# A change to a kernel

A Trainium2 kernel in raw Bass. Each change is traced through the code before it is run; then its result is given, and at the end why.

## The inputs

From the reference program:

~~~python
kernel_name = 'mk_decoder_preln_d2_seqx_r8_f8f5ca'
~~~

The reference program's inputs, by name, type and shape:

~~~text
x: float32 [8, 256, 256]
ctx_2048: float32 [8, 64, 256]
mask_BxS2_ff1: float32 [8, 64]
mask_BxS2_bk0: bool [8, 64]
L0_attn_w_qkv: float32 [256, 6144]
L0_attn_w_o: float32 [2048, 256]
L0_xattn_Wq: float32 [256, 256]
L0_xattn_bq: float32 [256]
L0_xattn_Wk: float32 [256, 256]
L0_xattn_bk: float32 [256]
L0_xattn_Wv: float32 [256, 256]
L0_xattn_bv: float32 [256]
L0_xattn_Wqf: float32 [64, 16]
L0_xattn_Wkf: float32 [64, 16]
L0_xattn_Wo: float32 [256, 256]
L0_xattn_bo: float32 [256]
L0_ffn_weight1: bfloat16 [704, 256]
L0_ffn_weight2: bfloat16 [704, 256]
L0_ffn_weight3: bfloat16 [256, 704]
L1_xattn_norm_w: float32 [256]
L1_xattn_wq: float32 [256, 256]
L1_xattn_wk: float32 [256, 256]
L1_xattn_wv: float32 [256, 256]
L1_xattn_wo: float32 [256, 256]
L1_xattn_wg: float32 [256, 256]
L1_ffn_c_fc: float32 [256, 1024]
L1_ffn_c_proj: float32 [256, 1024]
~~~

## The kernel

This version passes the check below. Parts that the changes do not touch are left out, as marked.

~~~python
from contextlib import ExitStack
import numpy as np
import concourse.bass as bass
from concourse import mybir
F32 = mybir.dt.float32
F16 = mybir.dt.float16
BF16 = mybir.dt.bfloat16
I32 = mybir.dt.int32
ALU = mybir.AluOpType
ACT = mybir.ActivationFunctionType
AX = mybir.AxisListType
RMAX = bass.bass_isa.ReduceOp.max
RADD = bass.bass_isa.ReduceOp.add
P = 128
B, S, D = 8, 256, 256
KT = D // P
ST = S // P
NT = B * ST
H, DH = 16, 128
M = 64
XH, XD = 16, 16
FD = 64
FF = 704
FFT = (FF + P - 1) // P
RB = 88
FR = FF // RB
F2 = 1024
F2T = F2 // P
SPLIT_TOP = 64.0
# ... lines 30 to 35 stand in the diff
SUB_POOL, N_POOL = False, False
XN_DVE = ("mem", "ter")
def _bf16(x):
# ... lines 39 to 54 left out
def attention_part(nc, g, block):
    ctx = ExitStack()
    sb = lambda n, s, d=F32: ctx.enter_context(nc.sbuf_tensor(n, s, d))
    sem = g.sem
    STEPS = H * NP
    TP = NT // NP
# ... lines 61 to 66 left out
    BLK = 64
# ... lines 68 to 70 left out
    CHUNK = -(-(2 * SUPER + KT * R3) // ROUNDS)
# ... lines 72 to 85 left out
    xn = sb("xn", [P, 2, D])
    stats = sb("ln_stats", [P, NT, 6])
    mv = sb("ln_mean_var", [P, NT, 2])
    rstd = sb("ln_rstd", [P, NT])
# ... lines 90 to 117 left out
    tall = sb("ternary_all", [P, 2])
    trec = sb("ternary_rec", [P, 2])
    table = sb("nf4_table", [P, COLS], BF16)
# ... lines 121 to 126 stand in the diff
    cabs = sb("nf4_centered_max", [RB, 3])
    rec3 = sb("nf4_rec3", [RB, 3])
    qf = sb("nf4_qf", [RB, 3], BF16)
    rqf = sb("nf4_rqf", [RB, 3])
    qs = sb("nf4_q", [RB, 3, SUPER], BF16)
    qr = sb("nf4_q_rounded", [RB, 3, SUPER])
    rep = sb("nf4_rep", [RB, 3, SUPER], BF16)
# ... lines 134 to 136 left out
    part = [sb("nf4_part0", [P, CHUNK * BLK], BF16), sb("nf4_part1", [P, CHUNK * BLK], BF16)]
# ... lines 138 to 196 left out
    cleared = sem("cleared")
    v1_ones = sem("v1_ones")
# ... lines 199 to 204 stand in the diff
    lv = sem("nf4_level_step")
    w3d_ready = sem("nf4_w3_ordered_ready")
# ... lines 207 to 238 left out
    def _(sp):
# ... lines 240 to 266 left out
        for n, a in enumerate(("w1_d", "w2_d")):
            sp.dma_start(table[0:RB, n * SUPER * BLK:(n + 1) * SUPER * BLK], flat(g.dram[a])).then_inc(loads_n, 16)
# ... lines 269 to 275 left out
        sp.dma_start(g.scratch[0].rearrange("(r c) -> r c", r=RB), s1[:, 2, :]).then_inc(rep_out, 16)
        sp.dma_start(g.scratch[1].rearrange("(r c) -> r c", r=RB), rep[:, 2, :]).then_inc(rep_out, 16)
# ... lines 278 to 291 left out
    def _(pool):
        def absmax_all(u):
            nc.gpsimd.partition_all_reduce(amall[:, u, :], amax[:, u, :], P, RMAX).then_inc(amall_ready, 1)
        def weights_lo(u):
            nc.gpsimd.tensor_tensor(wlo[:, u], wst[:, u], whi[:, u], ALU.subtract).then_inc(wlo_ready, 1)
        for n, m in enumerate((g.ident, g.identb, g.identh)):
# ... lines 298 to 302 left out
        nc.gpsimd.memset(vaug[:, :, :, :, :], 0.0).then_inc(cleared, 1)
        nc.gpsimd.memset(g.v1[:, :, :, :, :], 0.0).then_inc(cleared, 1)
# ... lines 305 to 310 stand in the diff
            if a:
                pool.wait_ge(v1_ones, 1)
# ... lines 313 to 316 left out
        nc.gpsimd.tensor_tensor(rstd[:, :], rstd[:, :], g.neg_half[:, 0:NT], ALU.pow).then_inc(rstd_ready, 1)
# ... lines 318 to 321 left out
        def step(i, c, h, nth, r):
# ... lines 323 to 327 left out
            if runs(i, 1):
# ... lines 329 to 332 left out
                nc.gpsimd.tensor_tensor(probl[:, s1_.par], prob[:, s1_.par], probh[:, s1_.par],
                                        ALU.subtract).then_inc(expl_ready, 1)
            if preps(i, c, 0):
                pool.wait_ge(amax_ready, h + 2)
# ... lines 337 to 344 stand in the diff
        run(pool, step)
    @block.scalar
    def _(act):
        def split_hi(u, h):
            for s in range(4):
                last = nc.scalar.activation(wst[:, u, s, :], wst[:, u, s, :], ACT.Copy, scale=wsc[:, u, s:s + 1])
            last.then_inc(wscaled, 1)
            act.wait_ge(wscaled, h + 1)
            nc.scalar.activation(whi[:, u], wst[:, u], ACT.Copy).then_inc(whi_ready, 1)
        def value_out_hi(u):
            nc.scalar.activation(mhi[:, u].rearrange("p k d -> p (k d)"), m_ps, ACT.Copy,
                                 scale=1.0 / SPLIT_TOP).then_inc(mhi_ready, 1)
        def token_half(t):
            act.wait_ge(xnt_full, t + 1)
            nc.scalar.activation(xnh[:, :, t * P:(t + 1) * P],
                                 qk_ps[t % 2][:, 0:KT * P].rearrange("p (k n) -> p k n", k=KT),
                                 ACT.Copy).then_inc(xnh_ready, 1)
# ... lines 362 to 365 left out
        for m in range(KT):
            act.wait_ge(k1_full, m + 1)
            nc.scalar.activation(g.k1t[:, m, :], bank[6 + m], ACT.Copy).then_inc(k1_ready, 1)
        for t in range(NT):
            token_half(t)
            if t % 4 == 1:
                q = t // 4
                act.wait_ge(v1_full, q + 1)
                for a in range(2):
                    rows = slice(a * M, (a + 1) * M)
# ... lines 376 to 379 left out
            if t % 4 == 3:
                q = t // 4
                act.wait_ge(kv_full, q + 1)
                for a in range(2):
                    rows, cols = slice(a * FD, (a + 1) * FD), slice(a * (XD + 1), (a + 1) * (XD + 1))
# ... lines 385 to 430 left out
        for q in range(2):
            act.wait_ge(wt_full, 5 + q)
            for k in range(3 * q, 3 * q + 3):
                rows = min(P, FF - k * P)
# ... lines 435 to 438 left out
    def _(dve):
# ... lines 440 to 475 left out
        for a in range(2):
            rows = slice(a * M, (a + 1) * M)
            nc.vector.memset(vaug[rows, :, a, :, XD:XD + 1], 1.0).then_inc(vaug_ready, 1)
            for p in range(NP):
                nc.vector.tensor_tensor(vaug[rows, p, a, :, 0:XD],
                                        bank[4 + p // 2][rows, p % 2 * D:(p % 2 + 1) * D].rearrange("p (h e) -> p h e", e=XD),
                                        bv0[rows, :].rearrange("p (h e) -> p h e", e=XD), ALU.add).then_inc(vaug_ready, 1)
# ... lines 483 to 485 left out
        def normalise(t):
            if t >= 2:
                dve.wait_ge(xnt_full, t - 1)
            nc.vector.tensor_scalar(xn[:, t % 2, :], g.X[:, t, :], mv[:, t, 0:1], rstd[:, t:t + 1],
                                    ALU.subtract, ALU.mult).then_inc(xn_ready, 1)
        def xn_lo(t):
            dve.wait_ge(xnh_ready, t + 1)
            nc.vector.tensor_tensor(xnl[:, :, t * P:(t + 1) * P],
                                    qk_ps[t % 2][:, 0:KT * P].rearrange("p (k n) -> p k n", k=KT),
                                    xnh[:, :, t * P:(t + 1) * P], ALU.subtract).then_inc(xnl_ready, 1)
# ... lines 496 to 513 left out
        def block_scales():
            dve.wait_ge(loads_n, 64)
            nc.vector.tensor_reduce(s1[:, 0:2, :], table[0:RB, 0:W12].rearrange("p (n b w) -> p n b w", n=2, w=BLK), AX.X,
                                    ALU.max, apply_absolute_value=True)
            chain(nc.vector.tensor_reduce(s1[:, 2, :], w3f[:, :].rearrange("p (b w) -> p b w", w=BLK), AX.X, ALU.max,
                                          apply_absolute_value=True))
# ... lines 520 to 525 stand in the diff
            dve.wait_ge(nall_ready, 1)
            chain(nc.vector.tensor_scalar(mean[:, :], sall[:, :], 1.0 / NBLK, None, ALU.mult))
            after_chain()
            chain(nc.vector.tensor_tensor(cen[:, :, :], s1[:, :, :], wide(mean), ALU.subtract))
            after_chain()
            chain(nc.vector.tensor_reduce(cabs[:, :], cen[:, :, :], AX.X, ALU.max, apply_absolute_value=True))
            after_chain()
            chain(nc.vector.reciprocal(rec3[:, :], cabs[:, :]))
# ... lines 534 to 550 left out
        def level_part(r, k):
            cols = table[:, bass.ds(r * (CHUNK * BLK), CHUNK * BLK)]
            by_block = lambda ap: ap.rearrange("p (b w) -> p b w", w=BLK)
            scale = lambda t: t[:, bass.ds(r * CHUNK, CHUNK)].unsqueeze(2).broadcast_to([P, CHUNK, BLK])
# ... lines 555 to 557 left out
            if k == 0:
                nc.vector.tensor_tensor(by_block(cols), by_block(cols), scale(divide), ALU.mult).then_inc(lv, 1)
# ... lines 560 to 581 left out
        def step(i, c, h, nth, r):
# ... lines 583 to 616 left out
            if runs(i, 2):
                dve.wait_ge(cs_full, i - 1)
                nc.vector.tensor_reduce(csraw[:, :], cs_ps[:, 0:2 * TP].rearrange("p (t a) -> p t a", a=2), AX.X,
                                        ALU.add).then_inc(csraw_ready, 1)
# ... lines 621 to 643 left out
            if i == 2:
                dve.wait_ge(rep_in, 32)
                nc.vector.reciprocal(divide[:, 2 * SUPER:2 * SUPER + KT * R3], s13[:, :]).then_inc(divide3, 1)
# ... lines 647 to 653 left out
            if i == TERNARY + 2:
                dve.wait_ge(tall_ready, 1)
                nc.vector.tensor_scalar(g.tscale[:, :], tall[:, :], 1.0 / (D * F2), 1e-5, ALU.mult,
                                        ALU.max).then_inc(tern, 1)
                dve.wait_ge(tern, 1)
                nc.vector.reciprocal(trec[:, :], g.tscale[:, :]).then_inc(tern, 1)
                nc.vector.tensor_scalar(g.tscale255[:, :], g.tscale[:, 1:2], 1.0 / 255.0, None, ALU.mult)
                dve.wait_ge(loads, 16 * LOADS)
                nc.vector.tensor_copy(g.maskf[:, :, :], maski[:, :].rearrange("p (b m) -> p b m", m=M)).then_inc(mask_ready, 1)
                dve.wait_ge(mask_ready, 1)
# ... lines 664 to 669 stand in the diff
                    nc.vector.tensor_copy(w3d[:, k, :, :], table[:, W12 + k * FF:W12 + (k + 1) * FF]
                                          .rearrange("p (r c) -> p c r", c=FR)).then_inc(w3d_ready, 1)
# ... lines 672 to 678 left out
    def _(pe):
# ... lines 680 to 748 left out
        def step(i, c, h, nth, r):
# ... lines 750 to 777 left out
            if runs(i, 2):
# ... lines 779 to 782 left out
                for b in range(2):
                    for t in range(ST):
                        rows = slice((TP * s2.p + b * ST + t) * P, (TP * s2.p + b * ST + t + 1) * P)
# ... lines 786 to 816 left out
        for q in range(2):
            for k in range(3 * q, 3 * q + 3):
                rows = min(P, FF - k * P)
# ... lines 820 to 825 left out
def streams_part(nc, g, block):
    ctx = ExitStack()
    R = range(STREAMS)
    sb = lambda n, sh, d=F32: [ctx.enter_context(nc.sbuf_tensor(f"{n}_{s}", sh, d)) for s in R]
    sem = g.sem
    ROUNDS = B // STREAMS
    HK = XH // KT
    xs = sb("x_stream", [P, ST, D])
    xn = sb("xn_stream", [P, ST, D])
    xt = sb("xt_stream", [P, KT, S])
    ot = sb("ot_stream", [P, KT, S])
    qt = sb("qt_stream", [P, KT, S])
    gate = sb("gate_stream", [P, ST, D])
    big = sb("big_stream", [P, 2048])
    mid = sb("mid_stream", [P, 1024])
    st6 = sb("stats_stream", [P, ST, 6])
    mv = sb("mv_stream", [P, ST, 2])
    rstd = sb("rstd_stream", [P, ST])
    shift = sb("shift_stream", [P, ST])
    den = sb("den_stream", [P, ST, XH])
    small = sb("small_stream", [P, 16])
    PA = [g.PS[:, 2 * s, :] for s in R]
    PB = [g.PS[:, 2 * s + 1, :] for s in R]
    tiles = lambda ap: ap.rearrange("p (t n) -> p t n", t=2)
    xh = [xt[s][:, 0, :].bitcast(F16).rearrange("p (k n) -> p k n", k=KT) for s in R]
# ... lines 851 to 856 stand in the diff
    kbd = [big[s][:, 1024:2048].rearrange("p (k h m) -> p k h m", k=KT, h=HK) for s in R]
    pt = [mid[s][:, :] for s in R]
    hid = [big[s][:, 0:F2] for s in R]
# ... lines 860 to 867 stand in the diff
    lin_q_full, lin_q = sem("lin_q_full"), sem("lin_q")
    lin_f_full, lin_f = [sem(f"lin_f_full{j}") for j in range(4)], [sem(f"lin_f{j}") for j in range(4)]
# ... lines 870 to 876 stand in the diff
    mem_q_full, mem_q, mem_g_full, mem_g, mem_kbd = (sem(f"mem_{k}") for k in ("q_full", "q", "g_full", "g", "kbd"))
    two = lambda k: [sem(f"mem_{k}{t}") for t in range(ST)]
    mem_s_full, mem_s, mem_max, mem_sub, mem_exp, mem_rden = (
        two(k) for k in ("s_full", "s", "max", "sub", "exp", "rden"))
    mem_pt_full, mem_pt, mem_o_full, mem_o = (two(k) for k in ("pt_full", "pt", "o_full", "o"))
# ... lines 882 to 890 stand in the diff
    norm_stages = lambda name: [f"{name}_{k}" for k in NORM]
    stages = ["copy"] + norm_stages("lin")
    stages += ["lin_q", "lin_qt", "lin_f0", "lin_f1", "lin_f2", "lin_f3", "lin_f4", "lin_o", "lin_den", "lin_rden",
               "lin_on", "lin_ot", "lin_ote", "lin_out", "lin_add"]
    stages += norm_stages("ffn") + [f"ffn_{m}" for m in range(2 * FFT + 3)] + ["ffn_out", "ffn_add"]
# ... lines 896 to 905 left out
    def in_turns(stage):
        for slot in range(len(stages) + LAG * (STREAMS - 1)):
            for s in R:
                if 0 <= slot - LAG * s < len(stages):
                    name = stages[slot - LAG * s]
                    layer, _, part = name.partition("_")
# ... lines 912 to 914 left out
    def tile_numbers(eng, it):
        return [eng.snap(it * FFT + (m + 1)) for m in range(FFT)]
    def subtract_max(eng, e, s, t, n):
        eng.wait_ge(mem_max[t], n[s])
        rows = prob[s].rearrange("p (h m) -> p h m", m=M)
        e.tensor_tensor(rows, rows, den[s][:, t, :].unsqueeze(2).broadcast_to([P, XH, M]), ALU.subtract).then_inc(mem_sub[t], 1)
    norms = {"lin": lin, "ffn": ffn, "fat": fat, "mem": mem, "ter": ter}
    tile_of = lambda layer: int(layer[3:])
    @block.sync
    def _(sp):
        for s in R:
            sp.sem_inc(out_free[s], 16)
        with sp.Fori(0, ROUNDS) as it:
            n = numbers(sp, it)
            for s in R:
                sp.wait_ge(ter["added"], n[s])
                sp.dma_start(g.out_tiles[:, bass.ds((it * STREAMS + s) * ST, ST), :], xs[s][:, :, :]).then_inc(
                    out_free[s], 16)
        for s in R:
            sp.wait_ge(out_free[s], 16 * (ROUNDS + 1))
    @block.gpsimd
# ... lines 936 to 941 stand in the diff
                    pool.wait_ge(ln["veps"], n[s])
                    nc.gpsimd.tensor_tensor(rstd[s][:, :], rstd[s][:, :], g.neg_half[:, 0:ST], ALU.pow).then_inc(
                        ln["powed"], 1)
                    pool.wait_ge(ln["powed"], n[s])
                    nc.gpsimd.tensor_tensor(shift[s][:, :], shift[s][:, :], rstd[s][:, :], ALU.mult).then_inc(
                        ln["rstd"], 1)
                elif part == "sub" and SUB_POOL:
                    subtract_max(pool, nc.gpsimd, s, tile_of(layer), n)
                elif part == "n" and N_POOL:
                    t = tile_of(layer)
# ... lines 952 to 957 stand in the diff
                        bias_added, 1)
            in_turns(stage)
    @block.scalar
    def _(act):
        with act.Fori(0, ROUNDS) as it:
            n = numbers(act, it)
            nm = tile_numbers(act, it)
            def stage(s, name, layer, part):
                if part == "xn" and layer not in XN_DVE:
                    ln = norms[layer]
                    act.wait_ge(ln["rstd"], n[s])
# ... lines 969 to 971 left out
                    last.then_inc(ln["xn"], 1)
                elif part == "xt":
                    ln = norms[layer]
                    act.wait_ge(ln["xt_full"], n[s])
                    if layer in ("lin", "fat"):
                        nc.scalar.activation(xt[s][:, :, :], tiles(PA[s]), ACT.Copy).then_inc(ln["xt_ready"], 1)
                    elif layer == "mem":
                        for k in range(KT):
                            last = nc.scalar.activation(xt[s][:, k, :], tiles(PA[s])[:, k, :], ACT.Copy,
                                                        scale=g.normw[:, k:k + 1])
                        last.then_inc(mem["xt_ready"], 1)
                    else:
                        nc.scalar.activation(xh[s], tiles(PA[s]), ACT.Copy).then_inc(ffn_hi if layer == "ffn" else ter_hi, 1)
                elif name == "lin_qt":
                    act.wait_ge(lin_q_full, n[s])
                    for m in range(KT):
                        last = nc.scalar.activation(qt[s][:, m, :], tiles(PB[s])[:, m, :], ACT.Identity,
                                                    bias=g.bq0[:, m:m + 1])
                    last.then_inc(lin_q, 1)
                elif name in ("lin_f1", "lin_f3"):
                    j = 0 if name == "lin_f1" else 2
                    act.wait_ge(lin_f_full[j], n[s])
                    nc.scalar.activation(qp[s][:, 2 * j:2 * j + 2, :], tiles(PA[s]), ACT.Relu).then_inc(lin_f[j], 1)
                elif name == "lin_ote":
                    act.wait_ge(lin_ot_full, n[s])
                    nc.scalar.activation(ot[s][:, :, :], tiles(PA[s]), ACT.Copy).then_inc(lin_ot, 1)
                elif layer == "ffn" and part.isdigit() and tile_at(int(part) - 1) is not None:
                    m = tile_at(int(part) - 1)
                    rows = min(P, FF - m * P)
# ... lines 1001 to 1006 stand in the diff
                        last = nc.scalar.activation(att[s][:, t, :], tiles(PB[s])[:, t, :], ACT.Exp,
                                                    bias=small[s][:, t:t + 1], accum_out=small[s][:, 2 + t:3 + t])
                    last.then_inc(fat_exp, 1)
                elif name == "fat_pte":
                    act.wait_ge(fat_pt_full, n[s])
                    nc.scalar.activation(attt[s], tiles(PA[s]), ACT.Copy).then_inc(fat_pt, 1)
                elif name == "mem_g":
                    act.wait_ge(mem_q_full, n[s])
                    nc.scalar.activation(qt[s][:, :, :], tiles(PB[s]), ACT.Copy).then_inc(mem_q, 1)
                elif name == "mem_ge":
                    act.wait_ge(mem_g_full, n[s])
                    nc.scalar.activation(gate[s][:, :, :], tiles(PA[s]), ACT.Tanh, scale=0.5).then_inc(mem_g, 1)
# ... lines 1019 to 1022 left out
                elif part == "pte":
                    t = tile_of(layer)
                    act.wait_ge(mem_pt_full[t], n[s])
                    nc.scalar.activation(pt[s], g.PS[:, 2 * s:2 * s + 2, :].rearrange("p b n -> p (b n)"),
                                         ACT.Copy).then_inc(mem_pt[t], 1)
                elif name == "mem_ote":
                    act.wait_ge(mem_ot_full, n[s])
                    nc.scalar.activation(ot[s][:, :, :], tiles(PB[s]), ACT.Copy).then_inc(mem_ot, 1)
                elif part == "m0":
                    t = tile_of(layer)
                    act.wait_ge(ter_max[t], n[s])
                    nc.scalar.activation(hid[s], g.PS[:, 2 * s:2 * s + 2, :].rearrange("p b n -> p (b n)"), ACT.Relu,
                                         scale=g.tscale[:, 0:1]).then_inc(ter_relu[t], 1)
                elif part == "c0":
                    t = tile_of(layer)
                    act.wait_ge(ter_relu[t], n[s])
                    nc.scalar.activation(hid[s], hid[s], ACT.Square).then_inc(ter_sq[t], 1)
                elif part == "nte":
                    t = tile_of(layer)
                    act.wait_ge(ter_nt_full[t], n[s])
                    nc.scalar.activation(numt[s], PA[s].bitcast(F16), ACT.Copy).then_inc(ter_nt[t], 1)
            in_turns(stage)
    @block.vector
    def _(dve):
# ... lines 1047 to 1049 left out
        with_sums = lambda bank: bank[:, 0:XH * (XD + 1)].rearrange("p (h c) -> p h c", c=XD + 1)
        before = {"lin": x_copied, "ffn": lin["added"], "fat": ffn["added"], "mem": fat["added"], "ter": mem["added"]}
        with dve.Fori(0, ROUNDS) as it:
# ... lines 1053 to 1072 stand in the diff
                                                ALU.add).then_inc(ln["veps"], 1)
                    else:
                        nc.vector.tensor_scalar(rstd[s][:, :], mv[s][:, :, 1], LN_EPS, None, ALU.add).then_inc(
                            ln["veps"], 1)
                elif part == "xn" and layer in XN_DVE:
                    dve.wait_ge(ln["rstd"], n[s])
                    for t in range(ST):
                        last = nc.vector.tensor_scalar(xn[s][:, t, :], xs[s][:, t, :], mv[s][:, t, 0:1],
                                                       rstd[s][:, t:t + 1], ALU.subtract, ALU.mult)
                    last.then_inc(ln["xn"], 1)
                elif part == "lo" and layer in ("ffn", "ter"):
                    dve.wait_ge(ffn_hi if layer == "ffn" else ter_hi, n[s])
                    nc.vector.tensor_tensor(xl[s], tiles(PA[s]), xh[s], ALU.subtract).then_inc(ln["xt_ready"], 1)
            def add_bank(s, full, bank, layer):
                dve.wait_ge(full, n[s])
                nc.vector.tensor_tensor(xs[s][:, :, :], xs[s][:, :, :], tiles(bank[s]), ALU.add).then_inc(
                    norms[layer]["added"], 1)
            def stage(s, name, layer, part):
                if part in NORM:
                    norm_stage(s, layer, part)
                elif name == "copy":
                    dve.wait_ge(out_free[s], it * 16 + 16)
                    dve.sem_inc(turn, 1)
                    nc.vector.tensor_copy(xs[s][:, :, :], g.X[:, bass.ds((it * STREAMS + s) * ST, ST), :]).then_inc(x_copied, 1)
                elif name in ("lin_f2", "lin_f4"):
                    j = 1 if name == "lin_f2" else 3
                    dve.wait_ge(lin_f_full[j], n[s])
                    nc.vector.tensor_scalar(qp[s][:, 2 * j:2 * j + 2, :], tiles(PB[s]), 0.0, None, ALU.max).then_inc(
# ... lines 1101 to 1106 left out
                elif name == "lin_rden":
                    dve.wait_ge(lin_den, n[s])
                    nc.vector.reciprocal(den[s][:, :, :], den[s][:, :, :]).then_inc(lin_rden, 1)
                elif name == "lin_on":
                    dve.wait_ge(lin_rden, n[s])
                    for t, bank in enumerate((PA[s], PB[s])):
                        last = nc.vector.tensor_tensor(heads(xn[s][:, t, :]), with_sums(bank)[:, :, 0:XD],
                                                       spread(den[s][:, t, :]), ALU.mult)
                    last.then_inc(lin_o, 1)
                elif name == "lin_add":
                    dve.wait_ge(bias_added, n[s])
                    add_bank(s, lin_out, PB, "lin")
                elif layer == "ffn" and part.isdigit():
                    m = tile_at(int(part) - 3)
# ... lines 1121 to 1127 stand in the diff
                    if m is not None:
                        rows = min(P, FF - m * P)
                        dve.wait_ge(ffn_tanh[s], nm[m])
                        nc.vector.scalar_tensor_tensor(out=ht[s][0:rows, m, :], in0=ht[s][0:rows, m, :], scalar=1.0,
# ... lines 1132 to 1138 stand in the diff
                elif name == "fat_rsum":
                    dve.wait_ge(fat_exp, n[s])
                    nc.vector.reciprocal(small[s][:, 2:4], small[s][:, 2:4]).then_inc(fat_rsum, 1)
                elif name == "fat_p":
                    dve.wait_ge(fat_rsum, n[s])
                    for t in range(KT):
                        last = nc.vector.tensor_scalar(att[s][:, t, :], att[s][:, t, :], small[s][:, 2 + t:3 + t], None,
# ... lines 1146 to 1155 left out
                elif name == "mem_go":
                    dve.wait_ge(mem_out, n[s])
                    nc.vector.scalar_tensor_tensor(out=gate[s][:, :, :], in0=gate[s][:, :, :], scalar=1.0, in1=tiles(PA[s]),
                                                   op0=ALU.add, op1=ALU.mult).then_inc(mem_go, 1)
                elif name == "mem_add":
                    dve.wait_ge(mem_go, n[s])
                    nc.vector.scalar_tensor_tensor(out=xs[s][:, :, :], in0=gate[s][:, :, :], scalar=0.5, in1=xs[s][:, :, :],
                                                   op0=ALU.mult, op1=ALU.add).then_inc(mem["added"], 1)
# ... lines 1164 to 1168 left out
            def memory_stage(s, t, part):
# ... lines 1170 to 1180 left out
                elif part == "max":
                    dve.wait_ge(mem_s[t], n[s])
                    nc.vector.tensor_reduce(den[s][:, t, :], by_head(s), AX.X, ALU.max).then_inc(mem_max[t], 1)
                elif part == "rd":
                    dve.wait_ge(mem_o_full[t], n[s])
                    nc.vector.reciprocal(den[s][:, t, :], with_sums(PA[s])[:, :, XD]).then_inc(mem_rden[t], 1)
                elif part == "on":
                    dve.wait_ge(mem_rden[t], n[s])
                    nc.vector.scalar_tensor_tensor(out=heads(xn[s][:, t, :]), in0=with_sums(PA[s])[:, :, 0:XD],
                                                   scalar=anykey[s], in1=spread(den[s][:, t, :]),
                                                   op0=ALU.mult, op1=ALU.mult).then_inc(mem_o[t], 1)
            def ternary_stage(s, t, part):
                if part == "max":
                    dve.wait_ge(ter_h_full[t], n[s])
                    nc.vector.tensor_reduce(small[s][:, 4:5], g.PS[:, 2 * s:2 * s + 2, :], AX.XY, ALU.max).then_inc(
                        ter_max[t], 1)
# ... lines 1197 to 1224 stand in the diff
                                                          op0=ALU.mult, op1=ALU.add)
                    last.then_inc(ter["added"] if t == ST - 1 else ter_first_added, 1)
            in_turns(stage)
    @block.tensor
    def _(pe):
# ... lines 1230 to 1247 left out
        with pe.Fori(0, ROUNDS) as it:
            n = numbers(pe, it)
            nm = tile_numbers(pe, it)
            def stage(s, name, layer, part):
                if part == "turn":
                    pe.wait_ge(norms[layer]["xn"], n[s])
                    turn_xn(PA, s).then_inc(norms[layer]["xt_full"], 1)
                elif name == "lin_q":
                    pe.wait_ge(lin["xt_ready"], n[s])
                    features_first(PB[s], g.wq0, xt[s]).then_inc(lin_q_full, 1)
# ... lines 1258 to 1275 left out
                elif name == "lin_ot":
                    pe.wait_ge(lin_o, n[s])
                    turn_xn(PA, s).then_inc(lin_ot_full, 1)
                elif name == "lin_out":
                    pe.wait_ge(lin_ot, n[s])
                    tokens_first(PB[s], ot[s], g.wo0).then_inc(lin_out, 1)
                elif layer == "ffn" and part.isdigit():
# ... lines 1283 to 1285 left out
                    rows = min(P, FF - m * P)
                    if m < 2:
                        pe.wait_ge(ffn["xt_ready"], n[s])
                    else:
                        pe.wait_ge(ffn_h[s], nm[m - 2])
                    bank = (PB, PA)[m % 2][s]
                    for w in range(2):
                        for k in range(KT):
                            for half, x in enumerate((xh[s], xl[s])):
                                last = nc.tensor.matmul(bank[0:rows, w * S:(w + 1) * S],
                                                        g.w12t[:, w, k, m * P:m * P + rows], x[:, k, :],
# ... lines 1297 to 1308 stand in the diff
                        for t in range(ST):
                            last = nc.tensor.matmul(tiles(PB[s])[:, i, :], xn[s][:, t, i * P:(i + 1) * P], xn[s][:, t, :],
                                                    start=t == 0, stop=t == ST - 1)
                    last.then_inc(fat_e_full, 1)
                elif name == "fat_pt":
                    pe.wait_ge(fat["xt_ready"], n[s])
# ... lines 1315 to 1320 left out
                elif name == "fat_out":
                    pe.wait_ge(fat_pt, n[s])
                    tokens_first(PB[s], xt[s], attt[s]).then_inc(fat_out, 1)
                elif name == "mem_q":
                    pe.wait_ge(mem["xt_ready"], n[s])
                    features_first(PB[s], g.wq1, xt[s]).then_inc(mem_q_full, 1)
                elif name == "mem_g":
                    tokens_first(PA[s], xt[s], g.wg1).then_inc(mem_g_full, 1)
                elif name == "mem_ot":
                    pe.wait_ge(mem_o[1], n[s])
                    turn_xn(PB, s).then_inc(mem_ot_full, 1)
                elif name == "mem_out":
                    pe.wait_ge(mem_ot, n[s])
                    tokens_first(PA[s], ot[s], g.wo1).then_inc(mem_out, 1)
# ... lines 1335 to 1363 left out
            def ternary_stage(s, t, part):
# ... lines 1365 to 1377 left out
                elif part == "nt":
                    pe.wait_ge(ter_n[t], n[s])
# ... lines 1380 to 1382 left out
                    last.then_inc(ter_nt_full[t], 1)
                elif part == "out":
                    pe.wait_ge(ter_nt[t], n[s])
# ... lines 1386 to 1388 left out
                    last.then_inc(ter_out[t], 1)
            in_turns(stage)
    ctx.close()
def tile_at(place):
    q, r = divmod(place, 4)
    m = 2 * q + r
    return m if r < 2 and 0 <= m < FFT else None
def decoder(nc, a, out):
# ... lines 1397 to 1399 left out
    sb = lambda n, s, d=F32: ctx.enter_context(nc.sbuf_tensor(n, s, d))
# ... lines 1401 to 1408 left out
    g.sem = part_sem
# ... lines 1410 to 1412 left out
    g.X = sb("X", [P, NT, D])
    g.ident = sb("ident", [P, P])
    g.identb = sb("ident_bf16", [P, P], BF16)
    g.identh = sb("ident_f16", [P, P], F16)
    g.neg_half = sb("neg_half", [P, NT])
    g.kv0 = sb("kv0", [P, B, XH // 2, 34])
    g.k1t = sb("k1_t", [P, KT, B * M])
    g.v1 = sb("v1", [P, B, XH // 2, 2, XD + 1])
# ... lines 1421 to 1427 stand in the diff
    g.tscale255 = sb("ternary_scale_255", [P, 1])
    g.small_loads = []
    def weight(name):
        t = sb(name, [P, KT, D])
# ... lines 1432 to 1443 left out
    g.PS = ctx.enter_context(nc.psum_tensor("banks", [P, 8, 512], F32))
# ... lines 1445 to 1491 left out
~~~

## The check

Each version is built for the chip and then run in the instruction-level simulator with its race detector on. The run must end, and the outputs must be finite and agree with the reference within bounds. A version can fail by a data race, a semaphore race, a deadlock, NaN or inf, wrong values, a read of memory that it has not written, or a refusal by the build. The simulator fills memory that was never written with NaN and refuses most reads of bytes that still belong to an earlier tile.

## Change 1, to the kernel above

~~~diff
--- before.py
+++ after.py
@@ -30,6 +30,7 @@
 ROUND = 12582912.0
 LN_EPS = 1e-5
 NEG = -1e30
+HIDDEN_TOP = 30000.0
 NP = 4
 STREAMS = 4
 LAG = 3
@@ -121,6 +122,9 @@
     w3f = sb("nf4_w3_flat", [RB, SUPER * BLK], BF16)
     s1 = sb("nf4_s1", [RB, 3, SUPER], BF16)
     srow = sb("nf4_row_sum", [RB, 3])
+    smax = sb("nf4_row_max", [P, 2])
+    sboth = sb("nf4_max", [P, 2])
+    sprod = sb("nf4_max_product", [P, 1])
     sall = sb("nf4_sum", [RB, 3])
     mean = sb("nf4_mean", [RB, 3], BF16)
     cen = sb("nf4_centered", [RB, 3, SUPER], BF16)
@@ -199,6 +203,7 @@
     mask_ready = sem("mask_ready")
     loads_n = sem("nf4_loads")
     nf = sem("nf4_scale_step")
+    smax_ready, hidden = sem("nf4_max_ready"), sem("hidden_scale_step")
     nsum_ready, nall_ready = sem("nf4_sum_ready"), sem("nf4_all_ready")
     rep_out, rep_in = sem("nf4_rep_out"), sem("nf4_rep_in")
     divide3 = sem("nf4_divide3")
@@ -305,6 +310,7 @@
         nc.gpsimd.memset(g.kv0[:, :, :, :], 0.0).then_inc(cleared, 1)
         nc.gpsimd.memset(table[:, :], 0.0).then_inc(cleared, 1)
         nc.gpsimd.memset(divide[:, :], 1.0).then_inc(cleared, 1)
+        nc.gpsimd.memset(smax[:, :], 0.0)
         nc.gpsimd.memset(repeat[:, :], 0.0).then_inc(cleared, 1)
         pool.wait_ge(cleared, 6)
         for a in range(2):
@@ -337,8 +343,9 @@
                 pool.sem_inc(pool_turn, 1)
                 absmax_all(un)
             if known(i) and i == 0:
-                pool.wait_ge(nsum_ready, 1)
+                pool.wait_ge(nsum_ready, 2)
                 nc.gpsimd.partition_all_reduce(sall[:, :], srow[:, :], RB, RADD).then_inc(nall_ready, 1)
+                nc.gpsimd.partition_all_reduce(sboth[:, :], smax[:, :], P, RMAX).then_inc(smax_ready, 1)
             if known(i) and i == TERNARY + 1:
                 pool.wait_ge(tsum_ready, 2)
                 nc.gpsimd.partition_all_reduce(tall[:, :], tsum[:, :], P, RADD).then_inc(tall_ready, 1)
@@ -520,6 +527,7 @@
             after_chain()
             nc.vector.tensor_reduce(srow[:, :], s1[:, :, :], AX.X, ALU.add).then_inc(nsum_ready, 1)
             dve.wait_ge(cleared, 6)
+            nc.vector.tensor_reduce(smax[0:RB, :], s1[:, 0:2, :], AX.X, ALU.max).then_inc(nsum_ready, 1)
             chain(nc.vector.reciprocal(divide[0:RB, 0:2 * SUPER], s1[:, 0:2, :].rearrange("p n b -> p (n b)")))
         def scale_codes():
             wide = lambda t: t[:, :].unsqueeze(2).broadcast_to([RB, 3, SUPER])
@@ -664,6 +672,15 @@
                 nc.vector.tensor_reduce(g.anykey[:, :], g.maskf[:, :, :], AX.X, ALU.max).then_inc(mask_ready, 1)
                 dve.wait_ge(mask_ready, 2)
                 nc.vector.tensor_scalar(g.maskf[:, :, :], g.maskf[:, :, :], -NEG, NEG, ALU.mult, ALU.add)
+                dve.wait_ge(smax_ready, 1)
+                nc.vector.tensor_tensor(sprod[:, :], sboth[:, 0:1], sboth[:, 1:2], ALU.mult).then_inc(hidden, 1)
+                dve.wait_ge(hidden, 1)
+                nc.vector.tensor_scalar(g.unhidden[:, :], sprod[:, :], 2.0 * D ** 2 / HIDDEN_TOP, 1e-30, ALU.mult,
+                                        ALU.max).then_inc(hidden, 1)
+                dve.wait_ge(hidden, 2)
+                nc.vector.reciprocal(sprod[:, :], g.unhidden[:, :]).then_inc(hidden, 1)
+                dve.wait_ge(hidden, 3)
+                nc.vector.tensor_scalar(g.half_hidden[:, :], sprod[:, :], 0.5, None, ALU.mult)
             if i == TERNARY + 3:
                 dve.wait_ge(lv, ROUNDS * 8 * STEP_OPS)
                 for k in range(KT):
@@ -851,6 +868,9 @@
     xl = [xt[s][:, 1, :].bitcast(F16).rearrange("p (k n) -> p k n", k=KT) for s in R]
     qp = [big[s][:, :].rearrange("p (j n) -> p j n", n=S) for s in R]
     ht = [big[s][:, 0:FFT * S].rearrange("p (m n) -> p m n", n=S) for s in R]
+    hh = [mid[s][:, 0:FFT * S // 2].bitcast(F16).rearrange("p (m n) -> p m n", n=S) for s in R]
+    flat16 = lambda t: t[:, :, :].rearrange("p k n -> p (k n)").bitcast(F16).rearrange("p (m n) -> p m n", n=S)
+    hl = lambda s, m: flat16(ot[s])[:, m] if m < 4 else flat16(qt[s])[:, m - 4]
     att = [big[s][:, 0:512].rearrange("p (t n) -> p t n", t=2) for s in R]
     attt = [big[s][:, 512:1024].rearrange("p (t n) -> p t n", t=2) for s in R]
     prob = [big[s][:, 0:1024] for s in R]
@@ -860,8 +880,9 @@
     num = [mid[s][:, 0:512].bitcast(F16) for s in R]
     numt = [mid[s][:, 512:1024].bitcast(F16) for s in R]
     def norm_sems(name):
-        return {k: sem(f"{name}_{k}") for k in ("stats", "mv", "veps", "powed", "rstd", "xn", "xt_full", "xt_ready", "added")}
+        return {k: sem(f"{name}_{k}") for k in ("veps", "powed", "rstd", "xn", "xt_full", "xt_ready", "added")}
     lin, ffn, fat, mem, ter = (norm_sems(k) for k in ("lin", "ffn", "fat", "mem", "ter"))
+    norm_step, ter_step = ([sem(f"{k}_step{s}") for s in R] for k in ("norm", "ter"))
     x_copied = sem("x_copied")
     turn, pool_turn = sem("dve_turn"), sem("pool_turn2")
     bias_added = sem("lin_bias_added")
@@ -870,7 +891,8 @@
     lin_o_full, lin_den, lin_rden, lin_o = (sem(f"lin_{k}") for k in ("o_full", "den", "rden", "o"))
     lin_ot_full, lin_ot, lin_out = (sem(f"lin_{k}") for k in ("ot_full", "ot", "out"))
     ffn_hi = sem("ffn_xt_hi")
-    ffn_ab, ffn_tanh, ffn_u, ffn_h = ([sem(f"ffn_{k}{s}") for s in R] for k in ("ab", "tanh", "u", "h"))
+    ffn_ab, ffn_tanh, ffn_u, ffn_h, ffn_hh, ffn_hl = (
+        [sem(f"ffn_{k}{s}") for s in R] for k in ("ab", "tanh", "u", "h", "h_hi", "h_lo"))
     ffn_out = sem("ffn_out")
     fat_e_full, fat_max, fat_exp, fat_rsum, fat_p = (sem(f"fat_{k}") for k in ("e_full", "max", "exp", "rsum", "p"))
     fat_pt_full, fat_pt, fat_out = (sem(f"fat_{k}") for k in ("pt_full", "pt", "out"))
@@ -882,9 +904,8 @@
     mem_ot_full, mem_ot, mem_out, mem_go = (sem(f"mem_{k}") for k in ("ot_full", "ot", "out", "go"))
     ter_hi = sem("ter_xt_hi")
     twot = lambda k: [sem(f"ter_{k}{t}") for t in range(ST)]
-    ter_h_full, ter_relu, ter_sq, ter_max, ter_m0, ter_m1, ter_m2, ter_c = (
-        twot(k) for k in ("h_full", "relu", "sq", "max", "m0", "m1", "m2", "c"))
-    ter_r, ter_n, ter_nt_full, ter_nt, ter_out, ter_c0 = (twot(k) for k in ("r", "n", "nt_full", "nt", "out", "c0"))
+    ter_h_full, ter_relu, ter_sq, ter_max = (twot(k) for k in ("h_full", "relu", "sq", "max"))
+    ter_r, ter_n, ter_nt_full, ter_nt, ter_out = (twot(k) for k in ("r", "n", "nt_full", "nt", "out"))
     ter_first_added = sem("ter_first_added")
     out_free = [sem(f"out_free{s}") for s in R]
     NORM = ["stats", "aggr", "eps", "xn", "turn", "xt", "lo"]
@@ -936,6 +957,7 @@
     def _(pool):
         with pool.Fori(0, ROUNDS) as it:
             n = numbers(pool, it)
+            nm = tile_numbers(pool, it)
             def stage(s, name, layer, part):
                 if part == "eps":
                     ln = norms[layer]
@@ -952,6 +974,12 @@
                     pool.wait_ge(ter_r[t], n[s])
                     pool.sem_inc(pool_turn, 1)
                     nc.gpsimd.tensor_scalar(num[s], hid[s], -ROUND, None, ALU.add).then_inc(ter_n[t], 1)
+                elif layer == "ffn" and part.isdigit() and tile_at(int(part) - 5) is not None:
+                    m = tile_at(int(part) - 5)
+                    rows = min(P, FF - m * P)
+                    pool.wait_ge(ffn_hh[s], nm[m])
+                    nc.gpsimd.tensor_tensor(hl(s, m)[0:rows], ht[s][0:rows, m, :], hh[s][0:rows, m, :],
+                                            ALU.subtract).then_inc(ffn_hl[s], 1)
                 elif name == "lin_xn":
                     pool.wait_ge(lin["xn"], n[s])
                     nc.gpsimd.tensor_tensor(xs[s][:, :, :], xs[s][:, :, :], g.bo0[:, :, :], ALU.add).then_inc(
@@ -1001,6 +1029,11 @@
                     act.wait_ge(ffn_ab[s], nm[m])
                     nc.scalar.activation(ht[s][0:rows, m, :], (PB, PA)[m % 2][s][0:rows, 0:S], ACT.Tanh,
                                          scale=0.5).then_inc(ffn_tanh[s], 1)
+                elif layer == "ffn" and part.isdigit() and tile_at(int(part) - 4) is not None:
+                    m = tile_at(int(part) - 4)
+                    rows = min(P, FF - m * P)
+                    act.wait_ge(ffn_h[s], nm[m])
+                    nc.scalar.activation(hh[s][0:rows, m, :], ht[s][0:rows, m, :], ACT.Copy).then_inc(ffn_hh[s], 1)
                 elif name == "fat_exp":
                     act.wait_ge(fat_max, n[s])
                     for t in range(KT):
@@ -1053,20 +1086,20 @@
             n = numbers(dve, it)
             nm = tile_numbers(dve, it)
             def norm_stage(s, layer, part):
-                ln = norms[layer]
+                ln, nth = norms[layer], list(norms).index(layer)
                 if part == "stats":
                     dve.wait_ge(before[layer], n[s])
                     for t in range(ST):
                         last = nc.vector.bn_stats(st6[s][:, t, :], xs[s][:, t, :])
-                    last.then_inc(ln["stats"], 1)
+                    last.then_inc(norm_step[s], 1)
                 elif part == "aggr":
-                    dve.wait_ge(ln["stats"], n[s])
+                    dve.wait_ge(norm_step[s], it * (2 * len(norms)) + (2 * nth + 1))
                     dve.sem_inc(turn, 1)
                     for t in range(ST):
                         last = nc.vector.bn_aggr(mv[s][:, t, :], st6[s][:, t, :])
-                    last.then_inc(ln["mv"], 1)
+                    last.then_inc(norm_step[s], 1)
                 elif part == "eps":
-                    dve.wait_ge(ln["mv"], n[s])
+                    dve.wait_ge(norm_step[s], it * (2 * len(norms)) + (2 * nth + 2))
                     nc.vector.tensor_scalar(shift[s][:, :], mv[s][:, :, 0], -1.0, None, ALU.mult)
                     if layer == "mem":
                         nc.vector.tensor_scalar(rstd[s][:, :], mv[s][:, :, 1], 1.0 + 1e-6, LN_EPS * 1e-6, ALU.mult,
@@ -1121,7 +1154,8 @@
                     if m is not None:
                         rows = min(P, FF - m * P)
                         dve.wait_ge(ffn_u[s], nm[m])
-                        nc.vector.scalar_tensor_tensor(out=ht[s][0:rows, m, :], in0=ht[s][0:rows, m, :], scalar=0.5,
+                        nc.vector.scalar_tensor_tensor(out=ht[s][0:rows, m, :], in0=ht[s][0:rows, m, :],
+                                                       scalar=g.half_hidden[0:rows, :],
                                                        in1=(PB, PA)[m % 2][s][0:rows, S:2 * S], op0=ALU.mult,
                                                        op1=ALU.mult).then_inc(ffn_h[s], 1)
                     m = tile_at(int(part) - 2)
@@ -1132,7 +1166,9 @@
                                                        in1=(PB, PA)[m % 2][s][0:rows, 0:S], op0=ALU.add,
                                                        op1=ALU.mult).then_inc(ffn_u[s], 1)
                 elif name == "ffn_add":
-                    add_bank(s, ffn_out, PB, "ffn")
+                    dve.wait_ge(ffn_out, n[s])
+                    nc.vector.scalar_tensor_tensor(out=xs[s][:, :, :], in0=tiles(PB[s]), scalar=g.unhidden[:, :],
+                                                   in1=xs[s][:, :, :], op0=ALU.mult, op1=ALU.add).then_inc(ffn["added"], 1)
                 elif name == "fat_max":
                     dve.wait_ge(fat_e_full, n[s])
                     nc.vector.tensor_reduce(small[s][:, 0:2], tiles(PB[s]), AX.X, ALU.max, negate=True).then_inc(fat_max, 1)
@@ -1197,28 +1233,28 @@
                 elif part == "m0":
                     dve.wait_ge(ter_max[t], n[s])
                     nc.vector.tensor_scalar(small[s][:, 5:6], small[s][:, 4:5], 0.0, g.tscale[:, 0:1], ALU.max,
-                                            ALU.mult).then_inc(ter_m0[t], 1)
+                                            ALU.mult).then_inc(ter_step[s], 1)
                 elif part == "m1":
-                    dve.wait_ge(ter_m0[t], n[s])
+                    dve.wait_ge(ter_step[s], it * (5 * ST) + (5 * t + 1))
                     nc.vector.tensor_scalar(small[s][:, 6:7], small[s][:, 5:6], small[s][:, 5:6], 1e-5, ALU.mult,
-                                            ALU.max).then_inc(ter_m1[t], 1)
+                                            ALU.max).then_inc(ter_step[s], 1)
                 elif part == "c0":
-                    dve.wait_ge(ter_m1[t], n[s])
-                    nc.vector.reciprocal(small[s][:, 7:8], small[s][:, 6:7]).then_inc(ter_c0[t], 1)
+                    dve.wait_ge(ter_step[s], it * (5 * ST) + (5 * t + 2))
+                    nc.vector.reciprocal(small[s][:, 7:8], small[s][:, 6:7]).then_inc(ter_step[s], 1)
                     nc.vector.tensor_scalar(small[s][:, 9 + t:10 + t], small[s][:, 6:7], g.tscale255[:, 0:1], None,
-                                            ALU.mult).then_inc(ter_m2[t], 1)
+                                            ALU.mult).then_inc(ter_step[s], 1)
                 elif part == "c":
-                    dve.wait_ge(ter_c0[t], n[s])
-                    nc.vector.tensor_scalar(small[s][:, 8:9], small[s][:, 7:8], 255.0, None, ALU.mult).then_inc(ter_c[t], 1)
+                    dve.wait_ge(ter_step[s], it * (5 * ST) + (5 * t + 3))
+                    nc.vector.tensor_scalar(small[s][:, 8:9], small[s][:, 7:8], 255.0, None, ALU.mult).then_inc(ter_step[s], 1)
                 elif part == "r":
-                    dve.wait_ge(ter_c[t], n[s])
+                    dve.wait_ge(ter_step[s], it * (5 * ST) + (5 * t + 5))
                     dve.wait_ge(ter_sq[t], n[s])
                     nc.vector.tensor_scalar(hid[s], hid[s], small[s][:, 8:9], ROUND, ALU.mult, ALU.add).then_inc(ter_r[t], 1)
                 elif part == "n" and not N_POOL:
                     dve.wait_ge(ter_r[t], n[s])
                     nc.vector.tensor_scalar(num[s], hid[s], -ROUND, None, ALU.add).then_inc(ter_n[t], 1)
                 elif part == "add":
-                    dve.wait_ge(ter_m2[t], n[s])
+                    dve.wait_ge(ter_step[s], it * (5 * ST) + (5 * t + 4))
                     dve.wait_ge(ter_out[t], n[s])
                     last = nc.vector.scalar_tensor_tensor(out=xs[s][:, t, :], in0=PB[s][:, 0:D],
                                                           scalar=small[s][:, 9 + t:10 + t], in1=xs[s][:, t, :],
@@ -1297,12 +1333,14 @@
                                                         start=k == 0 and half == 0, stop=k == KT - 1 and half == 1)
                     last.then_inc(ffn_ab[s], 1)
                 elif name == "ffn_out":
-                    pe.wait_ge(ffn_h[s], nm[-1])
+                    pe.wait_ge(ffn_hl[s], nm[-1])
                     for t in range(ST):
                         for m in range(FFT):
                             rows = min(P, FF - m * P)
-                            last = nc.tensor.matmul(tiles(PB[s])[:, t, :], ht[s][0:rows, m, t * P:(t + 1) * P],
-                                                    g.w3t[0:rows, m, :], start=m == 0, stop=m == FFT - 1)
+                            for half, h in enumerate((hh[s][:, m], hl(s, m))):
+                                last = nc.tensor.matmul(tiles(PB[s])[:, t, :], h[0:rows, t * P:(t + 1) * P],
+                                                        g.w3t[0:rows, m, :], start=m == 0 and half == 0,
+                                                        stop=m == FFT - 1 and half == 1)
                     last.then_inc(ffn_out, 1)
                 elif name == "fat_xt":
                     for i in range(KT):
@@ -1421,7 +1459,9 @@
     g.maskf = sb("mask_bias", [P, B, M])
     g.anykey = sb("any_key", [P, B])
     g.w12t = sb("w12_t", [P, 2, KT, FF], BF16)
-    g.w3t = sb("w3_t", [P, FFT, D])
+    g.w3t = sb("w3_t", [P, FFT, D], BF16)
+    g.unhidden = sb("hidden_unscale", [P, 1])
+    g.half_hidden = sb("half_hidden_scale", [P, 1])
     g.t1 = sb("ternary1", [P, KT, F2], F16)
     g.t2 = sb("ternary2_t", [P, F2T, D], F16)
     g.tscale = sb("ternary_scale", [P, 2])
~~~

### Trace

1. Hunks in order.
- `HIDDEN_TOP`: a constant.
- `smax`, `sboth`, `sprod`: small F32 SBUF tensors. Semaphores `smax_ready` and `hidden`.
- Pool: a memset of `smax`, `nsum_ready` threshold 1→2, and a second all-reduce.
- DVE `block_scales`: a max reduce into `smax[0:RB]`.
- DVE at `TERNARY + 2`: a chain producing `g.unhidden` and `g.half_hidden`.
- Aliases `hh` (in `mid`) and `hl` (in `ot`, `qt`), all F16.
- Norm semaphores merged into `norm_step[s]`, ternary ones into `ter_step[s]`. New `ffn_hh`, `ffn_hl`.
- Pool: ffn low half at place −5. ACT: ffn high half at place −4.
- DVE: gate scaled by `g.half_hidden`; `ffn_add` scaled by `g.unhidden`.
- PE: `ffn_out` with two F16 halves. `g.w3t` becomes BF16.

2. Does the uncounted `memset(smax)` race with the DVE write? The following `memset(repeat[:, :], 0.0).then_inc(cleared, 1)` is on the same Pool queue. Each Q7 core finishes its share of one instruction before the next, and completion needs all eight cores (Trainium skill, GPSIMD page). The sixth `cleared` therefore covers `smax`, and DVE has `dve.wait_ge(cleared, 6)` just before its reduce. Closed.

3. Is `nsum_ready` 2 reachable? The `srow` reduce gives 1 and the `smax` reduce gives 2. Between them DVE waits only for `cleared`, which Pool has already finished. Rows 88 to 127 of `smax` hold the memset zeros, so the all-reduce over P reads only written bytes. Closed.

4. Scale chain: `hidden` goes 1, 2, 3, with a wait before each dependent read; `sprod` is rewritten by the reciprocal after `hidden` 2. The normalised row has norm at most about 16, so each product is bounded by D times the weight maximum. With the factor 2, scaled hidden values are at most about 15000 and fit F16. `ffn_add` multiplies by `g.unhidden`, the inverse of the scale in `g.half_hidden`. No fault in the arithmetic.

5. `norm_step[s]`: five norms with two increments each, 10 per round. First trip, `lin`: stats gives 1, aggr waits 1 and gives 2, eps waits 2. `ter` (nth 4) waits 9 and 10. Round 1 starts at 10, giving 11. It closes.
`ter_step[s]`: tile 0 gives m0→1, m1→2, c0→3 and 4, c→5; tile 1 starts at 5. `c` waits 3, `r` waits 5, `add` waits 4, all matching the order of DVE increments. It closes as long as tile 1's `m0` follows tile 0's `c` in the stage list, whose lines are left out.

6. `hh` takes 6·128 = 768 of the 1024 words of `mid`. `hl` takes four F16 tiles in `ot` and two in `qt`. `ot` and `qt` were last read by PE for `lin`, which precedes `lin_add` and the whole ffn norm. The later `mem` writes follow `ffn_out` through `ffn["added"]`. Mixed F16 and BF16 matmul operands already occur with `g.w12t` and `xh`; neither is fp32. No overlap fault appears.

7. Placement of the ffn tiles. `tile_at` gives places 0→0, 1→1, 4→2, 5→3, 8→4, 9→5, otherwise None. Stages are `ffn_0` to `ffn_14` (`2 * FFT + 3` = 15).
- ACT tanh needs `tile_at(part - 1)`: parts 1, 2, 5, 6, 9, 10.
- ACT high half needs `tile_at(part - 4)`: parts 4, 5, 8, 9, 12, 13.
- Pool low half needs `tile_at(part - 5)`: parts 5, 6, 9, 10, 13, 14. The last fits.

8. Do the two ACT sets collide? At part 5, `tile_at(4)` is 2, so the tanh branch is taken. The high half of tile 1 is the following `elif layer == "ffn" and part.isdigit() and tile_at(int(part) - 4) is not None:`, which belongs to the same chain and is skipped. At part 9, `tile_at(8)` is 4, so tanh runs again and tile 3's high half is skipped. DVE avoids this for its two steps by using successive `if m is not None:` blocks; ACT does not.

9. Counts for stream 0, round 0. `ffn_hh[0]` rises at part 4 (m 0) to 1, part 8 (m 2) to 2, part 12 (m 4) to 3, part 13 (m 5) to 4. Four increments are made per round where `nm` expects six.
Pool waits `pool.wait_ge(ffn_hh[s], nm[m])`, with `nm[m]` = m+1 in round 0:
- m 0 passes at 1.
- m 1 passes at 2, on tile 2's increment, and reads `hh[:, 1]`, which this loop never wrote.
- m 2 passes at 3, m 3 at 4, reading unwritten `hh[:, 3]`.
- m 4 waits for 5, which never comes.

10. Could another increment supply the fifth? `ffn_hh` is incremented only in the ACT branch. Round 1's increments need ACT to get past round 0. PE's `ffn_out` waits `pe.wait_ge(ffn_hl[s], nm[-1])` = 6, and Pool has delivered four. `ffn_add` then never runs, nor `fat`, `mem`, `ter` for stream 0, and ACT blocks in the first round. The cycle is closed.

11. Is the bad read of `hh[:, 1]` stopped earlier? The printed aliases put only `pt`, `num`, `numt` and `hh` in `mid`, and the first three belong to later stages. Whether those bytes were never written or hold finite leftovers from `attention_part` depends on SBUF addresses and on left-out allocation lines. It could therefore surface as NaN or a refused read before the hang. The hang does not depend on that content.

12. Weighing. Certain on every schedule: two high-half stages are swallowed by the `elif` chain, `ffn_hh` stops at 4, Pool waits for 5 and PE for `ffn_hl` 6. Possible before it: the read of unwritten `hh` tile 1, as a NaN or an invalid read. The scale chain, merged counters and aliases close. The forecast is a deadlock in the first round's ffn, with the unwritten read as the main alternative.

Verdict before the run: it deadlocks (chance of passing: 3 in 100).

### Result

The version read memory that it had not written, or went out of bounds.

~~~text
RuntimeError: Attempt to read data for sbuf tensor mid_stream_0 (id: 129) accessed memory that's potentially conflicting with
  - k0_t (line 58, 
~~~

## Trying a fix

Step 8 found it, and steps 9 and 11 foresaw this symptom: `mid_stream_0` is stream 0's `mid`, the base of `hh[0]`, and its bytes still conflict with `k0_t`. The message is cut after that name. ACT needs both ffn steps at parts 5 and 9.

~~~diff
--- before.py
+++ after.py
@@ -1024,15 +1024,16 @@
                     act.wait_ge(lin_ot_full, n[s])
                     nc.scalar.activation(ot[s][:, :, :], tiles(PA[s]), ACT.Copy).then_inc(lin_ot, 1)
-                elif layer == "ffn" and part.isdigit() and tile_at(int(part) - 1) is not None:
+                elif layer == "ffn" and part.isdigit():
                     m = tile_at(int(part) - 1)
-                    rows = min(P, FF - m * P)
-                    act.wait_ge(ffn_ab[s], nm[m])
-                    nc.scalar.activation(ht[s][0:rows, m, :], (PB, PA)[m % 2][s][0:rows, 0:S], ACT.Tanh,
-                                         scale=0.5).then_inc(ffn_tanh[s], 1)
-                elif layer == "ffn" and part.isdigit() and tile_at(int(part) - 4) is not None:
+                    if m is not None:
+                        rows = min(P, FF - m * P)
+                        act.wait_ge(ffn_ab[s], nm[m])
+                        nc.scalar.activation(ht[s][0:rows, m, :], (PB, PA)[m % 2][s][0:rows, 0:S], ACT.Tanh,
+                                             scale=0.5).then_inc(ffn_tanh[s], 1)
                     m = tile_at(int(part) - 4)
-                    rows = min(P, FF - m * P)
-                    act.wait_ge(ffn_h[s], nm[m])
-                    nc.scalar.activation(hh[s][0:rows, m, :], ht[s][0:rows, m, :], ACT.Copy).then_inc(ffn_hh[s], 1)
+                    if m is not None:
+                        rows = min(P, FF - m * P)
+                        act.wait_ge(ffn_h[s], nm[m])
+                        nc.scalar.activation(hh[s][0:rows, m, :], ht[s][0:rows, m, :], ACT.Copy).then_inc(ffn_hh[s], 1)
                 elif name == "fat_exp":
                     act.wait_ge(fat_max, n[s])
~~~

Parts 4, 5, 8, 9, 12 and 13 now each raise `ffn_hh` in tile order, so Pool's waits reach 6 and every `hh` tile is written before it is read. At part 5 the tanh waits on tile 2's banks, which need only tile 0's `ffn_h`, so the two steps form no cycle. What remains open is what the early stop hid: the merged `ter_step` counts against a stage order that is left out, and the F16 accuracy of the hidden values. Chance of passing: 87 in 100.

The patched version passed the check.

The run confirms that with both ACT steps at parts 5 and 9 the version passes the whole check, which includes the merged `ter_step` counts and the value bounds that the forecast left open; it was not run on a chip. The patch cures the fault: it adds the copies of tiles 1 and 3, with the waits that those copies need, and gives up no part of the change. No other printed chain shows the same slip.

## Why change 1 failed

An `elif` chain runs at most one branch, so two steps that can fall on one part need separate tests, as DVE has. A counting semaphore carries no tile number: tile 2's copy stands in for tile 1's and releases Pool's read. The check's stated rule refuses that read, because the bytes still belong to an earlier tensor. Before the change ACT had one numbered ffn step, and PE read `ht` behind `ffn_h`, whose six increments all ran.

The message names no instruction, so whether the subtract of tile 1 or that of tile 3 was refused is not shown; Pool reaches tile 1 first in stream 0.

A chip would be harmed (not run): Pool would subtract leftover bytes, and then its wait for 5 on `ffn_hh`, which stops at 4 in the first round, would never be met.

The trace in hindsight. Steps 8 to 10 hold. Step 11 drew too little from a true sentence: "Whether those bytes were never written or hold finite leftovers from `attention_part` depends on SBUF addresses and on left-out allocation lines." Either case is refused or NaN under the check's stated rule, so the address did not matter to whether the read is bad. Its last sentence, "The hang does not depend on that content.", does not hold for the checked run, which a refused read ends before the hang.

The step 12 ranking then put the hang first, although step 9 itself has the m = 1 read at count 2, before the wait for 5. The shown `hh` alias and that order were enough: Pool must issue the m = 1 subtract before it can reach m = 4.

Step 2 stands: by the GPSIMD page of the Trainium skill an instruction completes only when all eight cores have signalled, idle ones included, and the patched version passes with the same uncounted `memset` of `smax`.

To carry over. When a second stage is added to an `elif` chain keyed on one part number, list the parts of both stages for overlaps; if a skipped stage feeds a counting semaphore, a later tile's increment can release a read of the skipped tile before the missing count hangs.
